# A change to a kernel

A Trainium2 kernel in raw Bass. Each change is traced through the code before it is run; then its result is given, and at the end why.

## The inputs

From the reference program:

~~~python
kernel_name = 'mk_gps_d1_gnn_r8_6ba634'
~~~

The reference program's inputs, by name, type and shape:

~~~text
x: float32 [6250, 256]
src: int32 [200000]
dst: int32 [200000]
L0_gnn_W_l: float32 [256, 256]
L0_gnn_b_l: float32 [256]
L0_gnn_W_r: float32 [256, 256]
L0_gnn_W_ln: float32 [256, 256]
L0_mix_w_qkv: float32 [256, 768]
L0_mix_b_qkv: float32 [768]
L0_mix_kln_g: float32 [32]
L0_mix_kln_b: float32 [32]
L0_mix_vln_g: float32 [32]
L0_mix_vln_b: float32 [32]
L0_mix_w1: float32 [256, 256]
L0_mix_b1: float32 [256]
L0_mix_w2: float32 [256, 256]
L0_mix_b2: float32 [256]
L0_ffn_Wr: float32 [256, 8]
L0_ffn_W1s: float32 [256, 1024]
L0_ffn_b1s: float32 [1024]
L0_ffn_W2s: float32 [1024, 256]
L0_ffn_b2s: float32 [256]
L0_ffn_W1p: float32 [8, 256, 1024]
L0_ffn_b1p: float32 [8, 1024]
L0_ffn_W2p: float32 [8, 1024, 256]
L0_ffn_b2p: float32 [8, 256]
~~~

## The kernel

This version passes the check below. Parts that the changes do not touch are left out, as marked.

~~~python
import concourse.bass as bass
from concourse import mybir
from contextlib import ExitStack
F32 = mybir.dt.float32
I16 = mybir.dt.int16
I32 = mybir.dt.int32
U32 = mybir.dt.uint32
ALU = mybir.AluOpType
ACT = mybir.ActivationFunctionType
AX = mybir.AxisListType.X
RMAX = bass.bass_isa.ReduceOp.max
IND = bass.IndirectOffsetOnAxis
ds = bass.ds
P = 128
NODES, D = 6250, 256
EDGES = 200000
NT = -(-NODES // P)
NP = NT * P
KD = D // P
U = 7
RING = 4
KT = 7
KI = -(-NT // KT)
NKV = NT
SLOT = ((0, 1), (2, 3), (4, 5), (6,))
# ... lines 26 to 31 stand in the diff
KF = F // P
E, TOPK = 8, 2
AHEAD = 2
PADROWS = NP + P
AREA = NP + P
SLOTS = E * AREA + P
BOTH = 2 * P
LAG = -(-(E * (BOTH - 1) + 1) // (TOPK * P))
PICK = LAG + 1
# ... lines 41 to 51 left out
RW = D + 2
Q = 4
WIN = P // Q
PARTS = [tuple(u for u in (2 * j, 2 * j + 1) if u < U) for j in range(Q)]
BEYOND = 64
def node_steps(eng, p_r, begin, step, plain, flush=None):
    touched = eng.alloc_register("touched")
    eng.reg_mov(p_r, 0)
    def both(edges):
        with eng.If_lt(p_r, 1):
            step(0, edges, second=False)
        with eng.Else():
            step(eng.snap(p_r, min_val=1, max_val=NT - 1), edges)
        eng.reg_add(p_r, p_r, 1)
    with eng.Fori(KI, NI) as it:
        edges = begin(it)
# ... lines 68 to 72 left out
    if flush is not None:
        flush()
    p = eng.snap(p_r, min_val=0, max_val=NT - 1)
    with eng.Fori(p, NT):
        both(None)
    step(NT, None, first=False)
class Word:
    def __init__(self, eng, row, most, name="word"):
        self.eng, self.row, self.most = eng, row, most
        self.word = eng.alloc_register(name)
    def look_up(self, it):
        self.eng.reg_mov(self.word, self.eng.value_load(self.row[:, ds(NI - it, 1)], min_val=0, max_val=self.most))
    def now(self):
        return self.eng.snap(self.word, min_val=0, max_val=self.most)
class Own:
    def __init__(self, eng, sem, ready):
        self.eng, self.sem, self.ready = eng, sem, ready
        self.done = eng.alloc_register("own_done")
        eng.reg_mov(self.done, 0)
    def mark(self, ins):
        ins.then_inc(self.sem, 1)
        self.eng.reg_add(self.done, self.done, 1)
# ... lines 95 to 97 left out
    def step(self, ins, constant_wait=False):
        ins.then_inc(self.sem, 1)
        self.eng.reg_add(self.done, self.done, 1)
# ... lines 101 to 103 left out
def gps_layer(nc, x, idx, dst, wl, bl, wr, wln, wkv, bkv, wq, bq, kvg, kvb, w1, b1, w2, b2, wrt,
# ... lines 105 to 107 left out
    with ctx:
        def sb(name, shape, dt=F32):
            return ctx.enter_context(nc.sbuf_tensor(name, shape, dt))
# ... lines 111 to 137 left out
        w1s_s = sb("w1s_s", [P, KD, F])
        b1s_s = sb("b1s_s", [P, KF])
        w2s_s = sb("w2s_s", [P, KF, D])
        b2s_s = sb("b2s_s", [P, D])
        rows4 = sb("rows4", [P, 4, D])
        xr_s, x2_s, xf_s, o_s = (rows4[:, i, :] for i in range(4))
        hmask_s, wq_s = rows4[:, 0:2, :], rows4[:, 2:4, :]
        m1_s = sb("m1_s", [P, KD, D])
        c1_s = sb("c1_s", [P, KD])
        region = sb("region", [P, NT * D + RING * U * RW])
        x_s = region[:, 0:NT * D].rearrange("p (t d) -> p t d", d=D)
# ... lines 149 to 158 stand in the diff
        b1p_s = region[:, at + E * D:at + E * (D + KF)].rearrange("p (e j) -> p e j", j=KF)
        assert at + E * (D + KF) <= NT * D
        late = sb("late", [P, NT * RW])
        agg_s = late[:, :].rearrange("p (t d) -> p t d", d=RW)
        dst_s = sb("dst_s", [P, (NG + 2) * U], I16)
        row_s = sb("row_s", [P, (NG + 2) * U], mybir.dt.uint8)
# ... lines 165 to 171 stand in the diff
        part_s = sb("part_s", [P, RW])
        NS = NG + 2
        span_s = sb("span_s", [1, 2 * NS], I32)
        word_s = sb("word_s", [1, 3, NI + 1], I32)
        hot_flat = onehot[:, :, :].rearrange("p a b -> p (a b)")
        tile_i = hot_flat[:, 0:2 * NS].bitcast(I32)
        node_i = hot_flat[:, 2 * NS:3 * NS].bitcast(I32)
        xg_s, yg_s, gb2_s = ([late[:, (2 * i + h) * RW:][:, 0:RW] for h in range(2)] for i in range(3))
        yg_s, gb2_s = ([a[:, 0:D] for a in b] for b in (yg_s, gb2_s))
        tick_s = [late[0:1, 6 * RW + h * KF:][:, 0:KF] for h in range(4)]
        pad_s = late[:, 7 * RW:8 * RW]
        stok_s = [sb(f"stok_s{h}", [P, 1], I32) for h in range(2)]
# ... lines 184 to 188 left out
        stok2_s = sb("stok2_s", [P, 2], I32)
        next2_s = sb("next2_s", [P, 2], I32)
        gate2_s = sb("gate2_s", [P, 2])
        pick_s = sb("pick_s", [1, 2], I32)
        pad_i = sb("pad_i", [1, E], I32)
# ... lines 194 to 198 left out
        dst32_s = flat[:, 0:(NG + 2) * U].bitcast(I32)
        rel_s = flat[:, 0:(NG + 2) * U]
# ... lines 201 to 206 left out
        list_rows = down_flat[0:1, 2 * Q * NS:2 * Q * NS + 4 * NI]
# ... lines 208 to 237 left out
        posi_s = sb("posi_s", [P, TOPK], I32)
# ... lines 239 to 242 left out
        tabi_s = late[0:1, tab_at + 4 * LIST:tab_at + 7 * LIST].bitcast(I32).rearrange("p (a b) -> p a b", b=LIST)
        bkv_s = act_s[0:1, :, :].rearrange("p a b -> p (a b)")
        nti_s = sb("nti_s", [1, 2, E], I32)
# ... lines 246 to 254 left out
                 p_h[0][:, :, :].rearrange("p a b -> p (a b)"), p_h[1][:, :, :].rearrange("p a b -> p (a b)"))[i % 4]
                for i in range(NT)]
        p_win, p_place = p_agg0[:, 0:RW], p_agg1[:, 0:RW]
        p_mix, p_gnn = (p_a[:, i:i + 2, :].rearrange("p a b -> p (a b)") for i in (0, 2))
        HALF = KF // 2
        up_bank = (p_h[0], p_h[1], p_a)
        h_wide = [up_bank[j // 2 % 3][:, j % 2 * 2:j % 2 * 2 + 2, :].rearrange("p a b -> p (a b)") for j in range(KF)]
        h_one = [p_h[j // HALF][:, j % HALF, :] for j in range(KF)]
# ... lines 263 to 269 stand in the diff
            pick taken rows rin rb dt dtc dh dgl dy dyg dw1 dw2
            bp w1p0 w1p1 w2p0 w2p1 pads tok0 tok1 bias0 bias1 xg0 xg1 yt ytc yh ygl yy yg0 yg1 scat""".split()
        S = {n: sem(f"s_{n}") for n in names}
        s_row = [sem(f"s_row{b}") for b in range(RING)]
        block = ctx.enter_context(nc.Block())
        def rows(ap, t, n=P):
            return ap[ds(t * n, n), :]
        def at_group(it, b):
            return it * -RING + (RING * NI + 1 - b)
# ... lines 279 to 288 left out
        for i, of in enumerate((kvg, kvb)):
            for r in range(P // HC):
                loads_late.append((kcol_s[r * HC:(r + 1) * HC, i:i + 1], of[0:1, 0:HC].rearrange("o d -> d o")))
        WLATE = 16 * len(loads_late)
        WTS = 16 * len(loads)
        @block.sync
        def _(sp):
            for c in range(NT // XCH):
                sp.dma_start(x_s[:, c * XCH:(c + 1) * XCH, :],
                             x[c * XCH * P:(c + 1) * XCH * P, :].rearrange("(t p) d -> p t d", p=P)
# ... lines 299 to 312 stand in the diff
            sp.dma_start(out[NP:NP + P // 2, :], zero_s[0:P // 2, :]).then_inc(S["ost"], 16)
            sp.wait_ge(S["xnst"], 16 * (NT // XCH))
            for to, of in loads_late:
                sp.dma_start(to, of).then_inc(S["wlate"], 16)
            sp.wait_ge(S["span"], 2)
# ... lines 318 to 326 stand in the diff
            e_r, o_r, picks = (sp.alloc_register(n) for n in ("expert", "first_row", "picks"))
            for r in (e_r, o_r, picks):
                sp.reg_mov(r, 0)
            unpicked, unpaired = sp.alloc_register("unpicked"), sp.alloc_register("unpaired")
            sp.reg_mov(unpicked, PICK - 1)
            sp.reg_mov(unpaired, FIRST - 1)
            def look_up_pick():
                sp.reg_add(picks, picks, 1)
# ... lines 335 to 338 left out
                sp.sem_inc(S["taken"], 1)
            def load_pair(p):
                e = sp.snap(e_r, min_val=0, max_val=E - 1)
                o = sp.snap(o_r, min_val=0, max_val=SLOTS - BOTH)
                d = sp.snap(picks, min_val=1, max_val=PAIRS)
# ... lines 344 to 347 left out
                sp.dma_start(rows2_s[:, :, :], slot_d[ds(o, BOTH), :].rearrange("(h p) w -> p h w", p=P)
                             ).then_inc(S["rows"], 16)
                sp.wait_ge(S["dh"], d * KF)
                sp.dma_start(w1p_s[0], w1p[ds(e, 1), :, :].squeeze(0).rearrange("(k p) f -> p k f", p=P)
                             ).then_inc(S["dw1"], 16)
                sp.wait_ge(S["dy"], d)
                sp.dma_start(w2p_s[0], w2p[ds(e, 1), :, :].squeeze(0).rearrange("(j p) d -> p j d", p=P)
                             ).then_inc(S["dw2"], 16)
            def step(p, edges, first=True, second=True):
# ... lines 357 to 360 left out
                    sp.dma_start(xnr_s[:, :], rows(xn_d, t)).then_inc(S["xnr"], 16)
                if edges is not None:
                    plain(edges)
                if second and first:
                    if not isinstance(p, int):
                        with sp.If_lt(unpicked, p_r):
                            look_up_pick()
                            load_pair(p)
# ... lines 369 to 382 stand in the diff
            p_r = sp.alloc_register("tile")
            node_steps(sp, p_r, lambda it: (it, word.now() >> RING), step, plain)
            flag, turned = sp.alloc_register("flag"), sp.alloc_register("turned")
            def load_weights(h, s):
                e = sp.value_load(tabi_s[0:1, 0, ds(s, 1)], min_val=0, max_val=E - 1)
                return (lambda: sp.dma_start(w1p_s[1 - h], w1p[ds(e, 1), :, :].squeeze(0).rearrange("(k p) f -> p k f", p=P)
                                             ).then_inc(S[f"w1p{h}"], 16),
                        lambda: sp.dma_start(w2p_s[1 - h], w2p[ds(e, 1), :, :].squeeze(0).rearrange("(j p) d -> p j d", p=P)
                                             ).then_inc(S[f"w2p{h}"], 16))
            def load_rows(h, s):
                o = sp.value_load(tabi_s[0:1, 1, ds(s, 1)], min_val=0, max_val=SLOTS - P)
                sp.dma_start(xg_s[h], slot_d[ds(o, P), :]).then_inc(S[f"xg{h}"], 16)
            sp.wait_ge(S["padi"], 1)
            for e in range(E):
                o = sp.value_load(pad_i[0:1, e:e + 1], min_val=0, max_val=SLOTS - P)
                sp.dma_start(slot_d[ds(o, P), :], pad_s).then_inc(S["pads"], 16)
# ... lines 399 to 412 left out
            with sp.Fori(0, STEPS // 2) as it:
                for h in range(2):
                    s = 2 * it + h
                    o = sp.value_load(tabi_s[0:1, 1, ds(s + AHEAD, 1)], min_val=0, max_val=SLOTS - P)
                    same = sp.value_load(tabi_s[0:1, 2, ds(s + AHEAD, 1)], min_val=0, max_val=1)
                    sp.reg_mov(turned, sp.snap(s + 1))
                    sp.wait_ge(S[f"tok{h}"], it + 1)
                    sp.wait_ge(S["yt"], turned)
                    sp.dma_start(xg_s[h], slot_d[ds(o, P), :]).then_inc(S[f"xg{h}"], 16)
# ... lines 422 to 438 left out
        def _(pool):
# ... lines 440 to 443 left out
                last = nc.gpsimd.memset(ring[b][:, :, D:RW], 1.0)
            last.then_inc(S["const"], 1)
            pool.wait_ge(S["const"], 3)
            for i in (2, 3):
                pool.dma_start(out[NP + i * P // 4:NP + (i + 1) * P // 4, :], zero_s[0:P // 4, :]
                               ).then_inc(S["scat"], 16)
                pool.dma_start(slot_d[SLOTS - P + i:SLOTS - P + i + 1, 0:D], zero_s[0:1, :]).then_inc(S["sc"], 16)
            pool.wait_ge(S["ext"], 1)
# ... lines 452 to 474 stand in the diff
                word.look_up(edges[0] + 1)
                plain(edges)
            def scatter_slots():
                pool.wait_ge(S["const"], 3)
                pool.wait_ge(S["pay"], turn)
                for k in range(TOPK):
                    pool.indirect_dma_start(out=slot_d, out_offset=IND(ap=posi_s[:, k:k + 1], axis=0),
                                            in_=xfp_s[:, k, :], in_offset=None).then_inc(S["sc"], 16)
            def add_pair(h):
# ... lines 484 to 487 left out
                pool.indirect_dma_start(out=out, out_offset=IND(ap=stok2_s[:, h:h + 1], axis=0),
                                        in_=yg2_s[:, h, :], in_offset=None, compute_op=ALU.add).then_inc(S["scat"], 16)
            def step(p, edges, first=True, second=True):
                if edges is not None:
                    word.look_up(edges[0] + 1)
                for b in range(RING):
                    if edges is not None:
                        gather_edges(b)
                    if b == 1 and second:
                        with pool.If_lt(unpaired, turn):
                            pool.reg_add(pairs, pairs, 1)
                            pool.reg_add(stored, stored, 16)
                            add_pair(0)
                    if b == 2 and second:
                        with pool.If_lt(one, turn):
                            scatter_slots()
# ... lines 504 to 511 stand in the diff
            one = pool.alloc_register("one")
            pool.reg_mov(one, 1)
            pool.wait_ge(S["span"], 2)
            word = Word(pool, word_s[0:1, 0, :], WIDE * NT - 1)
            word.look_up(KI)
            unpaired, pairs, pairs32, stored = (pool.alloc_register(n) for n in ("unpaired", "pairs", "pairs32", "stored"))
            pool.reg_mov(unpaired, FIRST)
            pool.reg_mov(pairs, 1)
            pool.reg_mov(pairs32, 32)
            pool.reg_mov(stored, 16 * (FIRST - 2))
            p_r = pool.alloc_register("tile")
            node_steps(pool, p_r, lambda it: (it, word.now() >> RING), step, next_edges)
            scatter_slots()
            pool.wait_ge(S["ost"], 16 * NT + 16)
            pool.reg_add(pairs, pairs, 1)
# ... lines 527 to 529 left out
            turn2 = pool.alloc_register("turn2")
            pool.reg_mov(turn2, 2)
            done16 = pool.alloc_register("done16")
            pool.reg_mov(done16, 32 * (PAIRS + 1))
            with pool.Fori(0, STEPS // 2) as it:
                for h in range(2):
# ... lines 536 to 538 left out
                    pool.indirect_dma_start(out=out, out_offset=IND(ap=stok_s[h][:, 0:1], axis=0),
                                            in_=yg_s[h][:, :], in_offset=None, compute_op=ALU.add
                                            ).then_inc(S["scat"], 16)
                    pool.reg_add(done16, done16, 16)
                pool.reg_add(turn2, turn2, 1)
            pool.wait_ge(S["scat"], 32 * (PAIRS + 1) + 16 * STEPS)
        @block.scalar
        def _(act):
# ... lines 547 to 562 left out
            def copy_xt_kv(m):
                act.wait_ge(S["kvt"], m + 1)
# ... lines 565 to 588 left out
            act.wait_ge(S["wlate"], WLATE)
            act.wait_ge(S["bqk"], 1)
            nc.scalar.activation(c_s[:, 0:2], p_h[1][:, 0, 0:2], ACT.Copy).then_inc(S["bqc"], 1)
            for n in ("tc", "relu", "g1"):
                act.sem_inc(S[n], 1)
            act.sem_inc(S["gl"], KF)
            act.sem_inc(S["xfp"], 1)
            pairs, unpaired = act.alloc_register("pairs"), act.alloc_register("unpaired")
            act.reg_mov(pairs, 0)
            act.reg_mov(unpaired, FIRST - 1)
            unturned = act.alloc_register("unturned")
            act.reg_mov(unturned, FIRST - 2)
            def pair(at, between):
                act.reg_add(pairs, pairs, 1)
                k = act.snap(pairs, min_val=1, max_val=PAIRS)
                act.wait_ge(S["rb"], k)
                for j in range(KF):
                    if j == at:
# ... lines 607 to 611 left out
            def copy_pair():
                act.wait_ge(S["dt"], act.snap(pairs, min_val=0, max_val=PAIRS - 1) + 2)
                nc.scalar.activation(xgt_s[:, :, :].rearrange("p k t -> p (k t)"), p_t[:, :, :].rearrange("p a b -> p (a b)"),
                                     ACT.Copy).then_inc(S["dtc"], 1)
            def step(p, edges, first=True, second=True):
# ... lines 617 to 665 left out
                if edges is not None:
                    word.look_up(edges[0] + 1)
# ... lines 668 to 676 left out
            word = Word(act, word_s[0:1, 0, :], WIDE * NT - 1)
            word.look_up(KI)
            p_r = act.alloc_register("tile")
            node_steps(act, p_r, lambda it: (it, word.now() >> RING), step, lambda edges: word.look_up(edges[0] + 1))
# ... lines 681 to 684 left out
            with act.Fori(0, STEPS // 2) as it:
# ... lines 686 to 696 left out
        def _(dve):
            V = nc.vector
            own = Own(dve, S["own_dve"], (S["const"], 3))
            for n in ("x2", "o", "pos", "pay", "rin", "taken", "dyg"):
                dve.sem_inc(S[n], 1)
            def layer_norm(c):
# ... lines 703 to 709 left out
                V.tensor_scalar(ve_s[:, 0:XCH], mv_s[:, :, 1:2].squeeze(2), EPS, None, ALU.add).then_inc(S["ve"], 1)
                dve.wait_ge(S["sd"], c + 1)
                own.step(V.reciprocal(rs_s[:, 0:XCH], sd_s[:, 0:XCH]))
                V.scalar_tensor_tensor(out=nb_s[:, :], in0=mv_s[:, :, 0:1].squeeze(2), scalar=-1.0, in1=rs_s[:, 0:XCH],
# ... lines 714 to 718 left out
            by_group = dst_s[:, :].rearrange("p (g u) -> p g u", u=U)
            paired, single = by_group[:, :, 0:U - 1].rearrange("p g (j r) -> p g j r", r=2), by_group[:, :, U - 1:U]
            def extents():
                dve.wait_ge(S["dstin"], 16)
                def pads_first(to):
                    V.tensor_copy(to[:, 0:2 * U], dst32_s[:, NG * U:])
                    return V.tensor_copy(to[:, 2 * U:], dst32_s[:, 0:NG * U])
# ... lines 726 to 746 left out
            dve.sem_inc(S["added"], 1)
            dve.sem_inc(S["part"], 1)
# ... lines 749 to 753 left out
            touch, other, word, spare_s = (list_rows[:, i * NI:(i + 1) * NI] for i in range(4))
            def group_of(row, b):
                return row[0:1, RING + 1 - b:][:, 0:RING * (NI - 1) + 1:RING]
# ... lines 757 to 760 left out
            while n < NI:
                V.tensor_tensor(other[:, n:NI], touch[:, n:NI], touch[:, 0:NI - n], ALU.max)
# ... lines 763 to 766 left out
            def pack(row, total, spare, terms):
                terms = [(group_of(source, b + shift), float(first * base ** b))
                         for source, shift, first, base in terms for b in range(RING)]
                for i, (part, factor) in enumerate(terms):
                    to = word_s[:, row, 1:] if i == len(terms) - 1 else spare
                    own.step(V.scalar_tensor_tensor(out=to, in0=part, scalar=factor, in1=total,
                                                    op0=ALU.mult, op1=ALU.add))
                    total, spare = spare, total
            own.step(V.tensor_copy(word, other))
            pack(0, word, spare_s, [(wide_f, 0, 1, 2)])
            own.step(V.tensor_scalar(word, other, float(WIDE), None, ALU.mult))
            pack(1, word, spare_s, [(wide_f, 1, 1, 2), (flag_s[0:1, :], 1, WIDE, 2)])
            own.step(V.memset(word, 0.0))
            pack(2, word, spare_s, [(span_s, 1, 1, 64)])
# ... lines 781 to 786 left out
            from_base = rel_s.rearrange("p (g u) -> p g u", u=U)
            V.tensor_tensor(from_base[:, :, 0:U - 1].rearrange("p g (j r) -> p g j r", r=2), paired,
                            span4_s[:, :, 0:Q - 1].unsqueeze(3).to_broadcast([P, NS, Q - 1, 2]), ALU.add)
            own.step(V.tensor_tensor(from_base[:, :, U - 1:U], single, span4_s[:, :, Q - 1:Q], ALU.add))
# ... lines 791 to 794 left out
            for j in range(Q):
                q = slice(j * WIN, (j + 1) * WIN)
                last = V.tensor_scalar(node_i[q, 0:NS], neg[q, :, j:j + 1].squeeze(2), -1.0, rcol_s[q, :],
# ... lines 798 to 801 left out
            dve.sem_inc(S["rel"], 1)
            xq = dve.alloc_register("extra_dve")
# ... lines 804 to 806 left out
            def hot(g, t):
                return V.scalar_tensor_tensor(out=onehot[:, :, :],
                                              in0=dst_s[:, ds(g * U, U)].unsqueeze(2).to_broadcast([P, U, P]),
                                              scalar=tcol_s[:, ds(t, 1)],
                                              in1=iota_s[:, :].unsqueeze(1).to_broadcast([P, U, P]),
                                              op0=ALU.subtract, op1=ALU.is_equal)
            def window(g, b):
                V.tensor_tensor(winhot[:, b % 2, :, :], row_s[:, ds(g * U, U)].unsqueeze(2).to_broadcast([P, U, WIN]),
                                iota_s[:, 0:WIN].unsqueeze(1).to_broadcast([P, U, WIN]), ALU.is_equal)
                V.tensor_scalar(placehot[:, b % 2, :], iota_s[:, :], node_s[:, ds(g, 1)], None, ALU.is_equal
                                ).then_inc(S["oneh"], 1)
            def add(t):
                a = agg_s[:, ds(t, 1), :]
                return V.tensor_tensor(a, a, p_place.unsqueeze(1), ALU.add)
            wide = dve.alloc_register("wide_dve")
            several = [dve.alloc_register(f"several{i}") for i in range(2)]
            last_r, tail_r, wide0 = (dve.alloc_register(n) for n in ("last_tile", "tail_tile", "wide_first"))
            word = Word(dve, word_s[0:1, 1, :], SEVERAL * NT - 1)
            tiles = Word(dve, word_s[0:1, 2, :], 64 ** RING - 1, "last_tiles")
            def look_up(it):
                word.look_up(it)
                tiles.look_up(it)
            def begin(it):
                bits = word.now()
                return it, bits >> (2 * RING), bits, tiles.now(), [dve.snap(last_r, min_val=0, max_val=NT - 1)]
            def extra(g, hi):
                lo = dve.value_load(span_s[0:1, ds(g + NS, 1)], min_val=0, max_val=NT - 1)
                with dve.Fori(lo, dve.snap(hi + 1)) as t:
                    t = dve.snap(t, min_val=0, max_val=NT - 1)
                    hot(g, t).then_inc(S["xoneh"], 1)
                    dve.wait_ge(S["const"], 3)
                    dve.wait_ge(S["xpass"], xq)
                    own.step(add(t))
                    dve.reg_add(xq, xq, 1)
            def state(edges, b):
                it, _, bits, tiles, last = edges
                dve.reg_mov(several[b % 2], (bits >> (RING + b - 1)) & 1)
                last.append(dve.snap((tiles >> (6 * (b - 1))) & 63).with_bounds(min_val=0, max_val=NT - 1))
# ... lines 845 to 853 left out
                with dve.If_eq(wide, 1):
                    extra(g, edges[4][b])
            def rest_later(edges):
                dve.reg_mov(wide0, (edges[2] >> (RING - 1)) & 1)
            def enter_edges(edges):
                finish(edges, -1)
                state(edges, 1)
                narrow(edges, 1)
# ... lines 862 to 871 stand in the diff
                g = RING * it + b
                mixed = at_group(it, b)
                def ready():
                    dve.wait_ge(S["const"], 3)
                    dve.wait_ge(S["placed"], g + 1)
                    dve.wait_ge(S["added"], g + 1)
                with dve.If_eq(several[b % 2], 0):
                    ready()
                    add(tile).then_inc(S["added"], 1)
                with dve.Else():
                    ready()
                    a = agg_s[:, ds(tile, 1), :].squeeze(1)
                    V.scalar_tensor_tensor(out=a, in0=p_place, scalar=upper_s[:, ds(mixed, 1)], in1=a,
                                           op0=ALU.mult, op1=ALU.add)
                    own.step(V.tensor_scalar(lower_s[:, 0:1], upper_s[:, ds(mixed, 1)], -1.0, 1.0, ALU.mult, ALU.add))
                    t = dve.snap(tile - 1).with_bounds(min_val=0, max_val=NT - 1)
                    a = agg_s[:, ds(t, 1), :].squeeze(1)
                    V.scalar_tensor_tensor(out=a, in0=p_place, scalar=lower_s[:, 0:1], in1=a,
                                           op0=ALU.mult, op1=ALU.add).then_inc(S["added"], 1)
# ... lines 891 to 916 left out
            dve.reg_mov(last_r, hi)
            extra(start, hi)
            dve.reg_mov(several[0], 0)
            window(start, 0)
            window(at_group(0, 1), 1)
            look_up(0)
            def kv_iteration(it):
                edges = begin(it)
# ... lines 925 to 930 stand in the diff
                            scale(m - 1)
                        squares(m)
                        if j == SLOT[b][0] and (it, b) != (KI - 1, RING - 1):
                            finish(edges, b)
                            if b == RING - 2:
                                look_up(it + 1)
                            if b < RING - 1:
                                state(edges, b + 2)
                            narrow(edges, b + 2)
# ... lines 940 to 945 stand in the diff
            scale(NT - 1)
            own.step(V.tensor_scalar(base_s[:, :], iota_s[:, 0:E], float(AREA), None, ALU.mult))
            pend, best, onef, cur, rows_f, was = (pickf_s[:, i, :] for i in range(6))
            own.step(V.tensor_copy(cur, base_s[0:1, :]), True)
            pairs, picks, e_next, e_now = (dve.alloc_register(n) for n in ("pairs", "picks", "expert_next", "expert_now"))
            unpicked, unpaired = dve.alloc_register("unpicked"), dve.alloc_register("unpaired")
            for r, v in ((pairs, 0), (picks, 0), (e_next, 0), (e_now, 0), (unpicked, PICK - 1), (unpaired, FIRST - 1)):
                dve.reg_mov(r, v)
            def pair_in():
                dve.reg_add(pairs, pairs, 1)
                dve.reg_mov(e_now, e_next)
                k = dve.snap(pairs, min_val=1, max_val=PAIRS)
                dve.wait_ge(S["const"], 3)
                dve.wait_ge(S["rows"], 16 * k)
                V.tensor_copy(next2_s[:, :], rows2_s[:, :, D:D + 1].squeeze(2).bitcast(I32))
                own.step(V.tensor_copy(gate2_s[:, :], rows2_s[:, :, D + 1:RW].squeeze(2)))
                dve.sem_inc(S["rin"], 1)
            def next_bias():
                e = dve.snap(e_next, min_val=0, max_val=E - 1)
                dve.wait_ge(S["const"], 3)
                dve.wait_ge(S["bp"], 32)
                V.tensor_copy(b1_h[0][:, :], b1p_s[:, ds(e, 1), :].squeeze(1)).then_inc(S["rb"], 1)
            def pick(p):
                dve.reg_add(picks, picks, 1)
                k = dve.snap(picks, min_val=1, max_val=PAIRS)
# ... lines 971 to 982 left out
                dve.sem_inc(S["pick"], 1)
                dve.reg_mov(e_next, dve.value_load(pick_s[0:1, 0:1], min_val=0, max_val=E - 1))
            def pair_out():
                k = dve.snap(pairs, min_val=1, max_val=PAIRS)
                e = dve.snap(e_now, min_val=0, max_val=E - 1)
# ... lines 988 to 991 left out
                for h in range(2):
                    i = V.tensor_tensor(yg2_s[:, h, :], p_y[:, h, :], b2p_s[:, ds(e, 1), :].squeeze(1), ALU.add)
                own.step(i)
                for h in range(2):
                    i = V.tensor_scalar(yg2_s[:, h, :], yg2_s[:, h, :], gate2_s[:, h:h + 1], None, ALU.mult)
                i.then_inc(S["dyg"], 1)
            gk, bk = kcol_s[:, 0:1], kcol_s[:, 1:2]
            blocks = [hmask_s[:, c, c * P:(c + 1) * P] for c in range(KD)]
# ... lines 1000 to 1005 stand in the diff
            own.step(last)
            dve.sem_inc(S["kvc"], 1)
            own.step(V.tensor_reduce(kcol_s[:, 2:4], sums_s[:, 0:KD, :], AX, ALU.add))
            own.step(V.tensor_scalar(kcol_s[:, 2:4], kcol_s[:, 2:4], 1.0 / HC, -float(NODES), ALU.mult, ALU.add))
            own.step(V.tensor_scalar(kcol_s[:, 4:5], bk, float(NODES), None, ALU.mult))
            for c in range(KD):
                last = V.scalar_tensor_tensor(out=kcol_s[:, 2 + c:3 + c], in0=kcol_s[:, 2 + c:3 + c], scalar=gk,
                                              in1=kcol_s[:, 4:5], op0=ALU.mult, op1=ALU.add)
# ... lines 1014 to 1030 left out
            at = p_t[:, :, :].rearrange("p (c a) b -> p c (a b)", c=KD)
            dve.wait_ge(S["at"], 1)
            for c, a in enumerate((mean_s, t1_s)):
                o = 1 - c
                last = V.tensor_copy(a[:, o * P:(o + 1) * P], at[:, c, o * P:(o + 1) * P])
                last = V.tensor_tensor(a[:, c * P:(c + 1) * P], at[:, c, c * P:(c + 1) * P], id_s[:, :], ALU.add)
# ... lines 1037 to 1040 left out
            def mean(p, edges):
                t = at_tile(p)
                dve.wait_ge(S["added"], NG + 1 if edges is None else RING * edges[0] + 1)
                own.step(V.tensor_scalar(c_s[:, 0:1], agg_s[:, ds(t, 1), D:D + 1].squeeze(1), 1.0, None, ALU.max))
                own.step(V.reciprocal(c_s[:, 1:2], c_s[:, 0:1]))
                V.tensor_scalar(mean_s[:, :], agg_s[:, ds(t, 1), 0:D].squeeze(1), c_s[:, 1:2], None, ALU.mult
# ... lines 1047 to 1065 left out
            def payload(p):
# ... lines 1067 to 1071 left out
                V.tensor_scalar(xfp_s[:, :, D:D + 1].squeeze(2).bitcast(I32), tcol_s[:, NT:NT + 1].to_broadcast([P, TOPK]),
                                tcol_s[:, ds(p * -1 + NT, 1)], None, ALU.add)
# ... lines 1074 to 1103 left out
            def padding():
                own.step(V.memset(pad_s, 0.0))
                own.step(V.tensor_scalar(pad_s[:, D:D + 1].bitcast(I32), tcol_s[:, NT:NT + 1], float(NP), None, ALU.add))
# ... lines 1107 to 1135 left out
            def only(least, part):
                with dve.If_lt(least, p_r):
                    part()
            def closing_step():
# ... lines 1140 to 1147 left out
                dve.sem_inc(S["yg0"], 1)
                shared_out(NT, y_bank[1])
                dve.wait_ge(S["o"], NT + 1)
                dve.sem_inc(S["yg1"], 1)
            def late_step():
                p = dve.snap(p_r, min_val=0, max_val=NT - 1)
                mean(p, None)
                def routed():
                    p = dve.snap(p_r, min_val=1, max_val=NT - 1)
# ... lines 1157 to 1163 left out
                only(none, lambda: shared_out(dve.snap(p_r, min_val=1, max_val=NT - 1)))
                normalise(p)
                def paid():
                    p = dve.snap(p_r, min_val=1, max_val=NT - 1)
# ... lines 1168 to 1170 left out
                dve.reg_add(p_r, p_r, 1)
            def iteration(edges):
                def node(part):
                    with dve.If_lt(p_r, touched):
                        part(dve.snap(p_r, min_val=0, max_val=NT - 1))
                def follows(part):
                    def checked():
                        with dve.If_lt(p_r, touched):
                            part(dve.snap(p_r, min_val=1, max_val=NT - 1))
# ... lines 1180 to 1187 left out
                def finish_node(p):
                    gnn_mix(p)
                    only(none, lambda: shared_out(dve.snap(p_r, min_val=1, max_val=NT - 1)))
                    normalise(p)
                def pay(p):
                    only(unpicked, next_bias)
                    payload(p)
                dve.reg_mov(touched, edges[1])
                enter_edges(edges)
                node(enter)
                follows(choose)
                finish(edges, 0)
                state(edges, 2)
# ... lines 1201 to 1218 stand in the diff
                with dve.If_lt(p_r, touched):
                    dve.reg_add(p_r, p_r, 1)
            dve.sem_inc(S["ex"], 1)
# ... lines 1222 to 1227 stand in the diff
            with dve.Fori(dve.snap(p_r, min_val=0, max_val=NT - 1), NT):
                late_step()
            closing_step()
            def rows_in(h, s, n):
                dve.wait_ge(S["const"], 3)
                dve.wait_ge(S[f"xg{h}"], 16 * n)
                dve.wait_ge(S[f"yg{h}"], n)
                e = dve.value_load(tabi_s[0:1, 0, ds(s, 1)], min_val=0, max_val=E - 1)
                own.step(V.tensor_copy(gate_s[h][:, :], xg_s[h][:, D + 1:RW]), True)
                own.step(V.tensor_scalar(gb2_s[h], b2p_s[:, ds(e, 1), :].squeeze(1), gate_s[h][:, :], None, ALU.mult),
                         True)
                V.tensor_copy(b1_h[h][:, :], b1p_s[:, ds(e, 1), :].squeeze(1)).then_inc(S[f"bias{h}"], 1)
# ... lines 1240 to 1242 left out
            with dve.Fori(0, STEPS // 2) as it:
                for h in range(2):
# ... lines 1245 to 1248 left out
                    V.tensor_copy(stok_s[h][:, :], xg_s[h][:, D:D + 1].bitcast(I32)).then_inc(S[f"tok{h}"], 1)
# ... lines 1250 to 1254 left out
        def _(pe):
            mm = nc.tensor.matmul
            pe.sem_inc(S["pass_"], RING)
# ... lines 1258 to 1260 left out
            xq = pe.alloc_register("extra_pe")
            pe.reg_mov(xq, 1)
            wide = pe.alloc_register("wide_pe")
            def sums(b):
                for u in range(U):
                    m = mm(p_place, onehot[:, u, :], ring[b][:, u, :], start=u == 0, stop=u == U - 1)
# ... lines 1267 to 1274 left out
            word = Word(pe, word_s[0:1, 0, :], WIDE * NT - 1)
            def begin(it):
                bits = word.now()
                return it, bits >> RING, bits
            def aggregate(edges, b):
# ... lines 1280 to 1282 left out
                pe.wait_ge(s_row[b], 16 * U * (it + 1))
                with pe.If_eq(wide, 1):
                    hi = pe.value_load(span_s[0:1, ds(at_group(it, b), 1)], min_val=0, max_val=NT - 1)
                    lo = pe.value_load(span_s[0:1, ds(at_group(it, b) + NS, 1)], min_val=0, max_val=NT - 1)
                    with pe.Fori(lo, pe.snap(hi + 1)):
                        pe.wait_ge(S["const"], 3)
                        pe.wait_ge(S["added"], g + 1)
                        pe.wait_ge(S["xoneh"], xq)
                        sums(b).then_inc(S["xpass"], 1)
                        pe.reg_add(xq, xq, 1)
                pe.wait_ge(S["oneh"], g + 1)
                pe.wait_ge(S["part"], g + 1)
                window_sums(b).then_inc(S["pass_"], 1)
                if b == 0:
                    word.look_up(it + 1)
            def place(edges, b):
                g = RING * edges[0] + b
                pe.wait_ge(S["part"], g + 2)
                pe.wait_ge(S["added"], g + 1)
                mm(p_place, placehot[:, b % 2, :], part_s[:, :], start=True, stop=True).then_inc(S["placed"], 1)
            def transpose(to, of):
                return nc.tensor.transpose(to, of, id_s[:, :])
            def turn_x(m):
# ... lines 1306 to 1309 left out
                t.then_inc(S["kvt"], 1)
# ... lines 1311 to 1329 left out
            def kv_iteration(it):
                edges = begin(it)
                for b in range(RING):
                    aggregate(edges, b)
                    for j in SLOT[b]:
# ... lines 1335 to 1342 left out
                        if j == SLOT[b][0] and (it, b) != (KI - 1, RING - 1):
                            place(edges, b)
            word.look_up(0)
            turn_x(0)
            for it in range(KI):
# ... lines 1348 to 1361 left out
            m.then_inc(S["at"], 1)
# ... lines 1363 to 1366 left out
            at = (mean_s, t1_s)
            for c in range(KD):
                for k in range(KD):
                    mm(p_h[0][:, 2 * c:2 * c + 2, :].rearrange("p a b -> p (a b)"), at[k][:, c * P:(c + 1) * P], w1_s[:, k, :],
# ... lines 1371 to 1377 left out
            for n in ("mix2", "y", "dt", "dy"):
                pe.sem_inc(S[n], 1)
            pe.sem_inc(S["h"], KF)
            pe.sem_inc(S["dh"], KF)
            pairs, unpaired = pe.alloc_register("pairs"), pe.alloc_register("unpaired")
            pe.reg_mov(pairs, 0)
            pe.reg_mov(unpaired, FIRST - 1)
            unturned = pe.alloc_register("unturned")
            pe.reg_mov(unturned, FIRST - 2)
            pe.wait_ge(S["c1"], 1)
            pe.wait_ge(S["wup"], 32)
# ... lines 1389 to 1445 left out
            def pair_no():
                return pe.snap(pairs, min_val=0, max_val=PAIRS - 1)
# ... lines 1448 to 1454 left out
            def pair_up(p, j):
# ... lines 1456 to 1463 left out
                for c in range(KD):
                    m = mm(h_wide[j], w1p_s[0][:, c, j * P:(j + 1) * P], xgt_s[:, c, :],
                           start=c == 0, stop=c == KD - 1)
                m.then_inc(S["dh"], 1)
            def pair_down(p, j):
# ... lines 1469 to 1473 left out
                for h in range(2):
                    m = mm(p_y[:, h, :], hid2_s[:, j, h * P:(h + 1) * P], w2p_s[0][:, j, :],
# ... lines 1476 to 1478 left out
            def step(p, edges, first=True, second=True):
                def sum_group(b):
                    if edges is not None:
# ... lines 1482 to 1499 left out
                def second_half():
# ... lines 1501 to 1504 left out
                    pe.reg_add(pairs, pairs, 1)
# ... lines 1506 to 1535 left out
                if not first:
                    pe.wait_ge(S["added"], NG + 1)
# ... lines 1538 to 1540 left out
                if second:
                    pe.wait_ge(S["o"], p)
                    pe.wait_ge(S["dyg"], pe.snap(pairs, min_val=0, max_val=PAIRS) + 1)
# ... lines 1544 to 1568 left out
            p_r = pe.alloc_register("tile")
            node_steps(pe, p_r, begin, step, plain, lambda: place((NI,), -1))
# ... lines 1571 to 1575 left out
            def up(s, h, j):
                for k in range(KD):
                    m = mm(h_one[j], w1p_s[1 - h][:, k, j * P:(j + 1) * P], yxt_s[h][:, k, :],
# ... lines 1579 to 1587 left out
            with pe.Fori(0, STEPS // 2) as it:
                for h in range(2):
# ... lines 1590 to 1595 left out
                    for j in range(KF):
# ... lines 1597 to 1601 left out
                        m = mm(y_bank[h], hid_s[:, j, :], w2p_s[1 - h][:, j, :],
# ... lines 1603 to 1608 left out
def kernel(**inputs):
    import numpy as np
    import concourse.bacc as bacc
    from concourse.bass_utils import run_bass_kernel_spmd as run
    v = {k: np.asarray(a) for k, a in inputs.items()}
    def by_rows(w):
        return w.reshape(w.shape[0] // P, P, -1).transpose(1, 0, 2)
    def column(b):
        return b.reshape(-1, P).T
    def wide(b):
        return np.broadcast_to(b.reshape(1, -1), (P, b.size))
    qkv = v["L0_mix_w_qkv"].reshape(D, HEADS, 3, HC)
# ... lines 1621 to 1627 stand in the diff
    slot0 = np.zeros((SLOTS, 2), np.int32)
# ... lines 1629 to 1635 stand in the diff
        "wkv": by_rows(np.concatenate([qkv[:, :, 1].reshape(D, D), qkv[:, :, 2].reshape(D, D)], 1)),
        "bkv": np.concatenate([bqkv[:, 1].reshape(1, D), bqkv[:, 2].reshape(1, D)], 1),
        "wq": by_rows(qkv[:, :, 0].reshape(D, D).T), "bq": column(bqkv[:, 0].reshape(D)),
        "kvg": wide(np.concatenate([v["L0_mix_kln_g"], v["L0_mix_vln_g"]])),
        "kvb": wide(np.concatenate([v["L0_mix_kln_b"], v["L0_mix_vln_b"]])),
        "w1": by_rows(v["L0_mix_w1"]), "b1": column(v["L0_mix_b1"]),
        "w2": by_rows(v["L0_mix_w2"]), "b2": wide(v["L0_mix_b2"]),
        "wrt": by_rows(v["L0_ffn_Wr"]),
        "w1s": by_rows(v["L0_ffn_W1s"]), "b1s": column(v["L0_ffn_b1s"]),
        "w2s": by_rows(v["L0_ffn_W2s"]), "b2s": wide(v["L0_ffn_b2s"]),
        "w1p": v["L0_ffn_W1p"], "b1p": v["L0_ffn_b1p"].reshape(E, KF, P).transpose(0, 2, 1),
        "w2p": v["L0_ffn_W2p"], "b2p": v["L0_ffn_b2p"],
        "ident": np.eye(P, dtype=np.float32),
        "triu": np.triu(np.ones((P, P), np.float32), 1),
        "valid": (np.arange(NKV * P).reshape(NKV, P).T < NODES).astype(np.float32),
        "iota": np.broadcast_to(np.arange(P, dtype=np.float32), (P, P)),
        "tcol": np.concatenate([np.broadcast_to(P * np.arange(NT, dtype=np.float32), (P, NT)),
                                np.arange(P, dtype=np.float32)[:, None]], 1),
        "eoff": np.broadcast_to(NP * np.arange(E, dtype=np.float32), (P, E)),
        "hmask": by_rows(np.kron(np.eye(HEADS, dtype=np.float32), np.ones((HC, HC), np.float32))),
# ... lines 1656 to 1659 left out
    for name in ["x", "idx", "dst"] + _WEIGHTS + _CONSTS:
        arr = np.ascontiguousarray(a[name])
# ... lines 1662 to 1667 left out
~~~

## The check

Each version is built for the chip and then run in the instruction-level simulator with its race detector on. The run must end, and the outputs must be finite and agree with the reference within bounds. A version can fail by a data race, a semaphore race, a deadlock, NaN or inf, wrong values, a read of memory that it has not written, or a refusal by the build. The simulator fills memory that was never written with NaN and refuses most reads of bytes that still belong to an earlier tile. The race detector takes semaphore waits and drains, with what follows from them, as order. Queue order serves between TensorE's matmuls and transposes, except in the row-tile case below; on another engine it does not order a compute instruction's write after an earlier compute instruction's read, whatever the distance. It also counts as data races, when nothing orders them, two engines on one PSUM bank and 32-partition quadrant, reads included; two matmuls from different row tiles of one tiling mode into one bank and quadrant; and two Pool instructions in which different Q7 cores both read or both write the same 16 partitions, the cores being counted from each operand's start partition. A wait on an engine's compute instruction covers its earlier compute instructions. Most reads of SBUF or PSUM bytes last written under another tensor's name are refused, padding included.

## Change 1, to the kernel above

~~~diff
--- before.py
+++ after.py
@@ -26,6 +26,9 @@
 assert KI * KT == NT
 NI = -(-EDGES // (P * U * RING))
 NG = NI * RING
+TURN = RING * U
+SOON = KI * TURN
+LATER = (NI - KI) * TURN
 HEADS, HC = 8, 32
 NH2 = 2 * HEADS
 F = 1024
@@ -149,10 +152,11 @@
         ring = [region[:, NT * D + b * U * RW:][:, 0:U * RW].rearrange("p (u d) -> p u d", d=RW) for b in range(RING)]
         at = 0
         w1p_s, w2p_s = [], []
-        for h in range(2):
-            w1p_s.append(region[:, at:at + KD * F].rearrange("p (k f) -> p k f", f=F))
-            w2p_s.append(region[:, at + KD * F:at + 2 * KD * F].rearrange("p (j d) -> p j d", d=D))
+        for h in (1, 0):
+            w1p_s.insert(0, region[:, at:at + KD * F].rearrange("p (k f) -> p k f", f=F))
+            w2p_s.insert(0, region[:, at + KD * F:at + 2 * KD * F].rearrange("p (j d) -> p j d", d=D))
             at += 2 * KD * F
+        later_s = w1p_s[1].rearrange("p k f -> p (k f)")[:, 0:LATER].bitcast(I32)
         hid2_s = region[:, at:at + 2 * F].rearrange("p (j t) -> p j t", t=BOTH)
         at += 2 * F
         b2p_s = region[:, at:at + E * D].rearrange("p (e d) -> p e d", d=D)
@@ -165,7 +169,8 @@
         node_s = sb("node_s", [P, NG + 2])
         upper_s = sb("upper_s", [P, NG + 2])
         lower_s = sb("lower_s", [P, 2])
-        idx_s = [sb(f"idx_s{b}", [P, U], I32) for b in range(RING)]
+        idx_s = sb("idx_s", [P, RING, U], I32)
+        soon_s = sb("soon_s", [P, SOON], I32)
         onehot = sb("onehot", [P, U, P])
         winhot = sb("winhot", [P, 2, U, WIN])
         placehot = sb("placehot", [P, 2, P])
@@ -263,7 +268,7 @@
         y_bank = (p_y[:, 0, :], p_agg1[:, 0:D])
         WIDE, SEVERAL = 2 ** RING, 4 ** RING
         names = """wts wlate const dstin xin0 xin1 xin2 xin3 xin4 xin5 xin6 xn nrm xna xnst aggz ext extr span own_dve
-            idx0 idx1 idx2 idx3 oneh pass_ part placed added xoneh xpass rel wup
+            idxin soon later idx oneh pass_ part placed added xoneh xpass rel wup
             wk wkc kvt kvtc proj kvn sq ssq ve sd kvp kvs kvc kvcs kvm at atc bqk bqc m1 c1
             xr xnr mean tm tc sage mix1 relu g1 mix2 x2 ve2 sd2 xf xfp txf xfc lg h gl y o ost
             mx ex sel cnt pos pay sc padi tab
@@ -299,14 +304,8 @@
                              ).then_inc(S[f"xin{c}"], 16)
                 if c == EXT_AT:
                     sp.dma_start(dst32_s, dst).then_inc(S["dstin"], 16)
-            def load_idx(b, rev):
-                sp.dma_start(idx_s[b][:, :], idx[ds(RING * rev + (RING - 1 - b), 1), :, :].squeeze(0)
-                             ).then_inc(S[f"idx{b}"], 16)
-            def next_idx(b, it, rev):
-                sp.wait_ge(s_row[b], 16 * U * (it + 1))
-                load_idx(b, rev)
-            for b in range(RING):
-                load_idx(b, NI - 1)
+            sp.dma_start(idx_s[:, :, :].rearrange("p b u -> p (b u)"), idx[:, 0:TURN]).then_inc(S["idxin"], 16)
+            sp.dma_start(soon_s[:, :], idx[:, TURN:TURN + SOON]).then_inc(S["soon"], 16)
             for to, of in loads:
                 sp.dma_start(to, of).then_inc(S["wts"], 16)
             sp.wait_ge(S["const"], 3)
@@ -318,9 +317,8 @@
             sp.wait_ge(S["rel"], 1)
             sp.dma_start(w1s_s[:, :, :], w1s).then_inc(S["wup"], 16)
             sp.dma_start(w2s_s[:, :, :], w2s).then_inc(S["wup"], 16)
-            with sp.Fori(0, KI) as it:
-                for b in range(RING):
-                    next_idx(b, it, it * -1 + (NI - 2))
+            sp.wait_ge(S["kvt"], KD * F // D)
+            sp.dma_start(later_s, idx[:, TURN + SOON:]).then_inc(S["later"], 16)
             sp.wait_ge(S["kvt"], NT)
             sp.dma_start(b1p_s, b1p.rearrange("e p j -> p e j")).then_inc(S["bp"], 16)
             sp.dma_start(b2p_s, b2p.unsqueeze(0).to_broadcast([P, E, D])).then_inc(S["bp"], 16)
@@ -369,14 +367,8 @@
                 if second and first:
                     sp.wait_ge(S["o"], p + 1)
                     sp.dma_start(rows(out, done), o_s[:, :]).then_inc(S["ost"], 16)
-            rev_r = sp.alloc_register("next_rows")
             def plain(edges):
-                rev = edges[0] * -1 + (NI - 1)
-                sp.reg_mov(rev_r, sp.snap(rev - ((rev + 63) >> 6)))
-                for b in range(RING):
-                    next_idx(b, edges[0], sp.snap(rev_r, min_val=0, max_val=NI - 1))
-                    if b == 0:
-                        word.look_up(edges[0] + 1)
+                word.look_up(edges[0] + 1)
             sp.wait_ge(S["c1"], 1)
             word = Word(sp, word_s[0:1, 0, :], WIDE * NT - 1)
             word.look_up(KI)
@@ -452,23 +444,22 @@
             nc.gpsimd.partition_all_reduce(extr_s[:, :], ext_s[:, :], P, RMAX).then_inc(S["extr"], 1)
             pool.wait_ge(S["xnst"], 16 * (NT // XCH))
             turn = pool.alloc_register("turn")
-            turn16 = pool.alloc_register("turn16")
             group = pool.alloc_register("group")
             pool.reg_mov(group, 2)
-            pool.reg_mov(turn16, 16)
+            pool.sem_inc(S["idx"], RING + 1)
+            pool.wait_ge(S["idxin"], 16)
             def gather_edges(b):
                 pool.wait_ge(S["const"], 3)
-                pool.wait_ge(S[f"idx{b}"], turn16)
+                pool.wait_ge(S["idx"], group)
                 pool.wait_ge(S["pass_"], group)
                 for u in range(U):
                     pool.indirect_dma_start(
                         out=ring[b][:, u, 0:D], out_offset=None, in_=xn_d,
-                        in_offset=IND(ap=idx_s[b][:, u:u + 1], axis=0)).then_inc(s_row[b], 16)
+                        in_offset=IND(ap=idx_s[:, b, u:u + 1], axis=0)).then_inc(s_row[b], 16)
                 pool.reg_add(group, group, 1)
             def plain(edges):
                 for b in range(RING):
                     gather_edges(b)
-                pool.reg_add(turn16, turn16, 16)
             with pool.Fori(0, KI) as it:
                 plain((it,))
             def next_edges(edges):
@@ -504,8 +495,6 @@
                         with pool.If_lt(unpaired, turn):
                             add_pair(1)
                             pool.reg_add(pairs32, pairs32, 32)
-                if edges is not None:
-                    pool.reg_add(turn16, turn16, 16)
                 pool.reg_add(turn, turn, 1)
             pool.wait_ge(S["sc"], 32)
             pool.reg_mov(turn, 0)
@@ -862,10 +851,13 @@
                 with dve.If_eq(wide0, 1):
                     extra(at_group(edges[0], 0), edges[4][0])
                 keep_part(edges, 0)
+                next_rows(later_s, edges[0] * TURN - KI * TURN, 0)
             def keep_part(edges, b):
                 dve.wait_ge(S["const"], 3)
                 dve.wait_ge(S["pass_"], RING * edges[0] + b + RING + 1)
                 V.tensor_copy(part_s[:, :], p_win).then_inc(S["part"], 1)
+            def next_rows(table, at, b):
+                V.tensor_copy(idx_s[:, b, :], table[:, ds(at + b * U, U)]).then_inc(S["idx"], 1)
             def finish(edges, b):
                 it, _, bits, tiles, last = edges
                 tile = last[b] if b >= 0 else dve.snap(tail_r, min_val=0, max_val=NT - 1)
@@ -925,6 +917,7 @@
                 state(edges, 1)
                 for b in range(RING):
                     keep_part(edges, b)
+                    next_rows(soon_s, it * TURN, b)
                     for j in SLOT[b]:
                         m = KT * it + j
                         if m:
@@ -940,6 +933,7 @@
                     if (it, b) != (KI - 1, RING - 1):
                         prepare_rest(edges, b + 1)
                 rest_later(edges)
+            dve.wait_ge(S["soon"], 16)
             null_weights()
             for it in range(KI):
                 kv_iteration(it)
@@ -1000,6 +994,7 @@
             gv, bv = (v[:, HC:].unsqueeze(1).to_broadcast([P, P // HC, HC]) for v in (kvg_s, kvb_s))
             def by_head(a):
                 return a.rearrange("p (h e) -> p h e", e=HC)
+            dve.wait_ge(S["wlate"], WLATE)
             dve.wait_ge(S["kvs"], NT + 1)
             for c in range(KD):
                 last = V.tensor_tensor(sums_s[:, c, :], p_y[:, c, 0:P], blocks[c], ALU.mult)
@@ -1201,18 +1196,21 @@
                 narrow(edges, 2)
                 prepare_rest(edges, 1)
                 keep_part(edges, 1)
+                next_rows(later_s, edges[0] * TURN - KI * TURN, 1)
                 follows(place)
                 finish(edges, 1)
                 state(edges, 3)
                 narrow(edges, 3)
                 prepare_rest(edges, 2)
                 keep_part(edges, 2)
+                next_rows(later_s, edges[0] * TURN - KI * TURN, 2)
                 finish(edges, 2)
                 look_up(edges[0] + 1)
                 state(edges, 4)
                 narrow(edges, 4)
                 prepare_rest(edges, 3)
                 keep_part(edges, 3)
+                next_rows(later_s, edges[0] * TURN - KI * TURN, 3)
                 rest_later(edges)
                 node(finish_node)
                 follows(pay)
@@ -1222,6 +1220,7 @@
             p_r, touched, none = (dve.alloc_register(n) for n in ("tile", "touched", "none"))
             dve.reg_mov(p_r, 0)
             dve.reg_mov(none, 0)
+            dve.wait_ge(S["later"], 16)
             with dve.Fori(KI, NI) as it:
                 iteration(begin(it))
             finish((NI, None, None, None, ()), -1)
@@ -1621,7 +1620,7 @@
     bqkv = v["L0_mix_b_qkv"].reshape(HEADS, 3, HC)
     x = np.zeros((NP, D), np.float32)
     x[:NODES] = v["x"]
-    src = np.zeros((NG + RING) * U * P, np.int32)
+    src = np.zeros(NG * U * P, np.int32)
     src[:EDGES] = v["src"]
     dst = np.full((NG + 2) * U * P, NP - 1, np.int32)
     dst[:EDGES] = v["dst"]
@@ -1629,7 +1628,7 @@
     slot0[:, 0] = NP + np.arange(SLOTS) % P
     a = {
         "x": x,
-        "idx": src.reshape(NG + RING, U, P).transpose(0, 2, 1),
+        "idx": np.concatenate([src.reshape(NI, RING, U, P)[::-1, ::-1].reshape(NG * U, P).T, src[0:TURN * P].reshape(TURN, P).T], 1),
         "dst": dst.reshape((NG + 2) * U, P).T,
         "wl": by_rows(v["L0_gnn_W_l"].T), "bl": column(v["L0_gnn_b_l"]),
         "wr": by_rows(v["L0_gnn_W_r"].T), "wln": by_rows(v["L0_gnn_W_ln"].T),
~~~

### Trace

1. The hunks, in order.
   - Constants TURN, SOON, LATER.
   - The `w1p_s`/`w2p_s` halves swap places in `region`, and `later_s` is a view of `w1p_s[1]`.
   - `idx_s` becomes one [P, RING, U] tensor, and `soon_s` is new.
   - Semaphores idx0..idx3 become idxin, soon, later, idx.
   - SP: `load_idx`/`next_idx` go; three table DMAs come; `plain` keeps only the look-up.
   - Pool: `turn16` goes; gathers wait `S["idx"]` on `group`.
   - DVE: `next_rows` follows every `keep_part`; waits on soon, later and wlate are added.
   - Host: `src` shortens and `idx` becomes 2-D.

2. Sizes. 200000/3584 gives NI = 56, so NG = 224, NT = 49, KI = 7. TURN = 28, SOON = 196, LATER = 49*28 = 1372. The host array has 224*7 = 1568 columns plus 28, so 1596; 28+196+1372 = 1596. `src` holds 224*7*128 = 200704 entries, at least 200000. The parts agree.

3. Order of rows. The old load for turn `it`, ring slot b took row `RING*rev + RING-1-b` with rev = 55-it. The new host code reverses both axes, so columns 28*it + 7*b hold that same group, with u then the partition. KV trip 0 copies `soon_s` column 0, which is idx column 28, turn 1. Trip 6 copies columns 168..195, turn 7. Trip 7 copies `later_s` column 0, idx column 224 = 8*28, turn 8. Trip 55 copies from 48*28 = 1344, and b = 3 ends at 1344+21+7 = 1372, the last 28 columns being the filler. No turn 56 is gathered, so the filler is never used. All slices stay in bounds.

4. Do the semaphore counts on `idx` fit? `pool.sem_inc(S["idx"], RING + 1)` gives 5 and `group` starts at 2. Turn 0 asks for 2, 3, 4, 5, all met, with `idxin` awaited first. Turn 1, b = 0 asks for 6; `next_rows` of trip 0, b = 0 makes it 6. In general turn it+1 slot b asks 4*it+b+6, and trip it slot b brings exactly that. Last: turn 55, b = 3 asks 225; trip 54, b = 3 gives 5+220 = 225. A DVE increment cannot precede the Pool's start value, because it follows `pass_` 5, which follows a gather issued after that start value. The counts meet one-to-one.

5. May `next_rows` overwrite indices that a gather still reads? It follows `keep_part`, which waits `pass_` at 4*it+b+5. That value comes from `window_sums(b)` of the same turn (start 4), issued after `pe.wait_ge(s_row[b], 16 * U * (it + 1))`: all seven gathers of this slot have completed. The Trainium skill states that the full DMA increment means the data has landed. The wait stands just ahead of both DVE instructions, so the write-after-read is ordered. The next gather reads after `idx`, whose increment rides on the copy itself. The first DVE write over the `idxin` DMA is ordered through Pool, s_row, PE and pass_.

6. Can the new wait close a cycle? The gather for (it+1, b) already needed `pass_` 4*it+b+6, meaning window_sums of the following group, which waits `part` >= g+1, meaning `keep_part(it, b)` is done. `next_rows(it, b)` is the next DVE instruction with no wait between. The Pool gains almost no later dependency, and DVE waits for nothing new in that copy.

7. `later_s` in `region`. With h = 1 first, `w1p_s[1]` is columns 0..2047, `w2p_s[1]` 2048..4095, `w1p_s[0]` 4096..6143, `w2p_s[0]` 6144..8191; `hid2_s` still starts at 8192. `later_s` covers 0..1371, that is x tiles 0 to 5. SP waits `kvt` >= 2*1024/256 = 8, so the transposes of tiles 0..7 are done; SP has also waited for every `xnst`, so the stores from `x_s` have landed. The act side reads the transposes from PSUM. The body of `turn_x` is left out, but act's `wait_ge(S["kvt"], m + 1)` fixes one increment per tile. The overwrite is ordered.

8. Who writes over `later_s` before trip 55? In `region`, `load_pair` writes only `w1p_s[0]` and `w2p_s[0]`, now from column 4096, after SP's `kvt` NT wait. `b1p_s` and `b2p_s` lie from 10240. `w1p_s[1]` is written by `load_weights(0, ...)`, which reads `tabi_s`; that table lies inside `late`, where `agg_s` lives. Its calls fall after SP's `padi` wait or in unprinted lines; the table can only follow the end of aggregation, after all `next_rows` on DVE. The deciding lines are left out, and the printed ones point to order.

9. Types. `next_rows` is an int32 to int32 `tensor_copy` on DVE; node numbers stay below 6250, under the 2^24 below which the Trainium skill gives VectorE integers as exact. Source and destination are SBUF. `later_s` is a bitcast of `region`, so the tensor name is unchanged. `soon_s` is written by its DMA and DVE waits `soon` 16 before the KV loop; `later` 16 is awaited before the node loop.

10. What goes with the removed SP waits? SP no longer waits on s_row, so it runs ahead. Its remaining DMAs stand behind xnst, kvt, o, dh, dy, c1; `bp` is waited by DVE, and `rows` and `wup` by their consumers. Any order that reached DVE through the chain of idx loads is also lost: the `loads_late` data (kcol_s, hmask_s) is such a case, and the new `dve.wait_ge(S["wlate"], WLATE)` supplies it before the first printed `blocks` read. SP issues those loads before its span wait, with only `xnst` ahead, so this wait ends. Whether another reader leaned on that chain lies partly in unprinted lines.

11. Look-ups. SP's `plain` still calls `word.look_up(edges[0] + 1)`; at it = 55 that reads column 0, as the other engines do. `begin` takes its value before that. Space: `soon_s` adds 784 bytes per partition, `idx_s` stays 112; the total cannot be formed. Semaphore count is unchanged at four for four.

12. Weighing. No step led to a failure. The riskiest new access is the `later` DMA over x tiles that are still recent, closed by `sp.wait_ge(S["kvt"], KD * F // D)`; next is the overwrite of `idx_s`, closed by the `pass_` wait in `keep_part`. The remaining doubt is a lost transitive order in unprinted lines, which would show as a data race. The forecast is a pass.

Verdict before the run: it passes the check (chance of passing: 83 in 100).

### Result

The version passed the check.

## Why change 1 passed

A near version failed with a data race:

~~~text
RaceCondition: Single-core race (core 0)
READ(rows4) without proper synchronization with prior op WRITE(rows4) that updates s_wlate to 288, but this READ only waited on s_wlate >= 0. The prior op is SDMA packets on HWDGE queue of SP (qSPDynamicHW) engines 0,1,2,3,4,5,6,7,8,9,10,11,12,13,14,15 (#34 on engine 0).
Prior Instruction I-88 :  SP DMACopy out=[dt.float32@rows4_set:[[1024, 128], [1, 512]]] in=[dt.float32@in_hmask_set:[[512, 128], [1, 512]]] queue=qSPDynamicHW mode=Copy oob_is_err=True cce_op=AluOpType.bypass single_packet=False ant_dge_precooked=True  update:S[s_wlate]+=16
[cut]
~~~

From that version to this one:

~~~diff
--- before.py
+++ after.py
@@ -995,4 +995,5 @@
             def by_head(a):
                 return a.rearrange("p (h e) -> p h e", e=HC)
+            dve.wait_ge(S["wlate"], WLATE)
             dve.wait_ge(S["kvs"], NT + 1)
             for c in range(KD):
~~~

The easiest break is an order that the removed loads carried. SP issues `loads_late`, among them the DMA into `rows4` (`hmask_s`), and DVE reads it through `blocks` in `V.tensor_tensor(sums_s[:, c, :], p_y[:, c, 0:P], blocks[c], ALU.mult)`.

Deciding rule, from the message: a read of bytes that a DMA on SP's queue writes needs a wait that covers that DMA. The near version lacked only `dve.wait_ge(S["wlate"], WLATE)`, and its message says a READ of `rows4` "only waited on s_wlate >= 0", while the prior write from `in_hmask_set` brings it to 288. The message's visible part does not name the reader; it is likely this multiply.

In the kernel before the change, SP issued per-turn index DMAs after `loads_late`. Pool waited on them, and DVE followed through `s_row`, `pass_`. The Trainium skill states that a semaphore increment lands only after every earlier write of that SDMA engine, so those waits likely covered the `rows4` write. The detector's use of that rule is not printed.

The change removes these DMAs. `soon` is issued before `loads_late`, `later` is awaited only before the node loop, and `next_rows` needs no SP DMA per turn. The direct wait restores the order. The index overwrite holds through the `pass_` wait in `keep_part`.

On a chip. No chip run of this version is shown, and a pass in the simulator leaves that open.

The trace in hindsight. The forecast was right. Step 10 decided it: it saw that order through the index loads is lost, named `hmask_s`, and found the `wlate` wait that replaces it.

Step 10 is false in "with only `xnst` ahead": `sp.wait_ge(S["const"], 3)` also stands ahead of those loads. Step 12 ranked the `later` DMA and the `idx_s` overwrite as riskiest, yet the near version failed on `rows4`.

Step 8, on what overwrites `w1p_s[1]`, and step 10, on other readers of the lost chain, rested partly on left-out lines; the pass settles both for the simulator. The counts 1596, 225, 8 and 1372 hold.

To carry over. When a change removes repeated DMAs from a queue, check which earlier DMAs on that queue were covered only by waits on the removed ones, and look for a wait, direct or through another engine, that covers them before each reader.
